# A change to a kernel

A Trainium2 kernel in Tile for eight cores. Each change is traced through the code before it is run; then its result is given, and at the end why.

## The inputs

From the reference program:

~~~python
kernel_name = 'mk_decoder_postln_d1_seqx_r4_565eb8'
~~~

The reference program's inputs, by name, type and shape, before any split over the cores:

~~~text
x: bfloat16 [8, 512, 256]
ctx_1024: bfloat16 [8, 512, 256]
L0_attn_Wq: bfloat16 [256, 256]
L0_attn_bq: bfloat16 [256]
L0_attn_Wk: bfloat16 [256, 64]
L0_attn_bk: bfloat16 [64]
L0_attn_Wv: bfloat16 [256, 64]
L0_attn_bv: bfloat16 [64]
L0_attn_Wo: bfloat16 [256, 256]
L0_attn_bo: bfloat16 [256]
L0_xattn_W_Q: bfloat16 [16, 256, 64]
L0_xattn_W_K: bfloat16 [16, 256, 64]
L0_xattn_W_V: bfloat16 [16, 256, 64]
L0_xattn_W_O: bfloat16 [16, 64, 256]
L0_xattn_b_Q: bfloat16 [16, 64]
L0_xattn_b_K: bfloat16 [16, 64]
L0_xattn_b_V: bfloat16 [16, 64]
L0_xattn_b_O: bfloat16 [256]
L0_ffn_gate_w: bfloat16 [256, 64]
L0_ffn_shared_gate_w: bfloat16 [256, 1]
L0_ffn_shared_gate_up_w: bfloat16 [256, 1024]
L0_ffn_shared_down_w: bfloat16 [512, 256]
L0_ffn_expert_gate_up_w: bfloat16 [64, 256, 256]
L0_ffn_expert_down_w: bfloat16 [64, 128, 256]
~~~

## The kernel

This version passes the check below.

~~~python
import numpy as np
import concourse.bass as bass
from concourse import mybir
BF = mybir.dt.bfloat16
F32 = mybir.dt.float32
I32 = mybir.dt.int32
AF = mybir.ActivationFunctionType
ALU = mybir.AluOpType
AX = mybir.AxisListType.X
GROUPS = [list(range(8))]
MAGIC = 12582912.0
_ALL = ("core_a", "core_b", "hbm")
DUMP = None
def input_shard_spec():
    return {
        "x": (_ALL, None, None),
        "ctx_1024": (_ALL, None, None),
        "L0_ffn_expert_gate_up_w": (_ALL, None, None),
        "L0_ffn_expert_down_w": (_ALL, None, None),
    }
def _constants():
    p = np.arange(128)
    ident = np.eye(128, dtype=np.float32)
    negge = -(p[:, None] >= p[None, :]).astype(np.float32)
    ones = np.ones((128, 128), np.float32)
    reset = np.ones((128, 8, 32), np.float32)
    reset[:, :, 0] = 0
    iolo = np.broadcast_to(np.arange(16)[:, None], (16, 8)).reshape(1, 128)
    iohi = np.broadcast_to(np.arange(8)[:, None], (8, 8)).reshape(1, 64)
    tval = np.broadcast_to(np.arange(32)[:, None], (32, 64)).reshape(1, 2048)
    dmask = (p[:, None] % 8 == np.arange(8)[None, :]).astype(np.float32)
    lomask = (p[:, None] // 8 == np.arange(16)[None, :]).astype(np.float32)
    e128 = np.broadcast_to((128 * np.arange(8))[:, None], (8, 32)).reshape(1, 256)
    own = 128 * np.arange(8)[None, :] + p[:, None] + 128
    pcol = p[:, None].astype(np.float32)
    parts = dict(ident=ident, negge=negge, ones=ones, dmask=dmask, lomask=lomask,
                 iolo=np.broadcast_to(iolo, (128, 128)), iohi=np.broadcast_to(iohi, (128, 64)),
                 tval=np.broadcast_to(tval, (128, 2048)))
    parts32 = dict(reset=reset.reshape(128, 256), e128=np.broadcast_to(e128, (128, 256)), own=own, pcol=pcol,
                   ident=ident)
    return parts, parts32
def kernel(tc, ins, outs):
    nc = tc.nc
    import ml_dtypes
    from contextlib import ExitStack
    V, S, G, T, SY = nc.vector, nc.scalar, nc.gpsimd, nc.tensor, nc.sync
    out = outs[0]
    I = lambda n: ins[n]
    with ExitStack() as es:
        cp = es.enter_context(tc.tile_pool(name="const", bufs=1))
        wk = es.enter_context(tc.tile_pool(name="work", bufs=2))
        att = ExitStack()
        apool = att.enter_context(tc.tile_pool(name="attn", bufs=1))
        cur = {"p": apool}
        keep = {"x2r", "x2b", "x2T", "gw", "sgu", "sdn", "egu", "edn", "zeros", "nhalf", "k16", "k32"}
        pp = att.enter_context(tc.tile_pool(name="probs", bufs=4))
        ps = es.enter_context(tc.tile_pool(name="ps_s", bufs=2, space=bass.MemoryType.PSUM))
        pa = es.enter_context(tc.tile_pool(name="ps_a", bufs=2, space=bass.MemoryType.PSUM))
        pm = es.enter_context(tc.tile_pool(name="ps_m", bufs=2, space=bass.MemoryType.PSUM))
        dr = es.enter_context(tc.tile_pool(name="dram", bufs=1, space=bass.MemoryType.DRAM))
        def ct(name, shape, dt=BF):
            return (cp if name in keep else cur["p"]).tile(shape, dt, name=name)
        def load(name, shape, src, dt=BF, eng=None):
            t = ct(name, shape, dt)
            (eng or SY).dma_start(out=t[:], in_=src)
            return t
        def dump(name, ap):
            if DUMP is not None:
                DUMP(nc, name, ap)
        c16, c32 = _constants()
        n16 = sum(v.shape[1] for v in c16.values())
        n32 = sum(v.shape[1] for v in c32.values())
        cat16 = np.concatenate([np.asarray(v, np.float32) for v in c16.values()], 1).astype(ml_dtypes.bfloat16)
        cat32 = np.concatenate([np.asarray(v, np.float32) for v in c32.values()], 1).astype(np.float32)
        keep.update({"gw", "zeros"})
        d16 = nc.inline_tensor(cat16, name="cat16")
        d32 = nc.inline_tensor(cat32, name="cat32")
        k16 = ct("k16", [128, n16])
        k32 = ct("k32", [128, n32], F32)
        x_sb = load("x_sb", [128, 4, 256], I("x")[:, :, :].rearrange("o (i p) h -> p (o i) h", p=128))
        S.dma_start(out=k16[:, 0:128], in_=d16[:, 0:128])
        wq = load("wq", [128, 2, 256], I("L0_attn_Wq")[:, :].rearrange("(a p) n -> p a n", p=128))
        wkk = load("wkk", [128, 2, 64], I("L0_attn_Wk")[:, :].rearrange("(a p) n -> p a n", p=128), eng=S)
        wv = load("wv", [128, 2, 64], I("L0_attn_Wv")[:, :].rearrange("(a p) n -> p a n", p=128), eng=S)
        K16, o = {}, 0
        for k, v in c16.items():
            K16[k] = k16[:, o:o + v.shape[1]]
            o += v.shape[1]
        K32, o = {}, 0
        for k, v in c32.items():
            K32[k] = k32[:, o:o + v.shape[1]]
            o += v.shape[1]
        ident = K16["ident"]
        br = ct("br", [32, 128])
        G.memset(br[:], 0.0)
        G.dma_start(out=br[0:4, :].rearrange("g (h c) -> g h c", c=32)[:, :, 0:16],
                    in_=I("L0_attn_bq")[:].rearrange("(h g d) -> g h d", h=4, g=4))
        G.dma_start(out=br[4:5, :].rearrange("g (h c) -> g h c", c=32)[:, :, 0:16],
                    in_=I("L0_attn_bk")[:].rearrange("(g h d) -> g h d", g=1, h=4))
        S.dma_start(out=br[5:13, :], in_=I("L0_xattn_b_Q")[:, :].rearrange("(a b) e -> a (b e)", b=2))
        S.dma_start(out=br[13:21, :], in_=I("L0_xattn_b_K")[:, :].rearrange("(a b) e -> a (b e)", b=2))
        wqp = ct("wqp", [128, 2, 4, 4, 32])
        G.memset(wqp[:].bitcast(mybir.dt.uint32), 0)
        wkp = ct("wkp", [128, 2, 4, 32])
        G.memset(wkp[:].bitcast(mybir.dt.uint32), 0)
        bv = load("bv", [128, 64], I("L0_attn_bv")[:].partition_broadcast(128), eng=G)
        kTp = ct("kTp", [128, 4, 512])
        G.memset(kTp[:].bitcast(mybir.dt.uint32), 0)
        KT = ct("KT", [128, 16, 512])
        c_sb = load("c_sb", [128, 4, 256], I("ctx_1024")[:, :, :].rearrange("o (i p) h -> p (o i) h", p=128))
        bo = load("bo", [128, 256], I("L0_attn_bo")[:].partition_broadcast(128), eng=G)
        WK = ct("WK", [128, 2, 16, 64])
        for a in range(2):
            SY.dma_start(out=WK[:, a], in_=I("L0_xattn_W_K")[:, a * 128:(a + 1) * 128, :].rearrange("h p e -> p h e"))
        wo = load("wo", [128, 2, 256], I("L0_attn_Wo")[:, :].rearrange("(a p) n -> p a n", p=128))
        WV = ct("WV", [128, 2, 16, 64])
        for a in range(2):
            SY.dma_start(out=WV[:, a], in_=I("L0_xattn_W_V")[:, a * 128:(a + 1) * 128, :].rearrange("h p e -> p h e"))
        bV = load("bV", [128, 1024], I("L0_xattn_b_V")[:, :].rearrange("h e -> (h e)").partition_broadcast(128), eng=G)
        WQ = ct("WQ", [128, 2, 16, 64])
        for a in range(2):
            SY.dma_start(out=WQ[:, a], in_=I("L0_xattn_W_Q")[:, a * 128:(a + 1) * 128, :].rearrange("h p e -> p h e"))
        for hf in range(2):
            G.memset(KT[64 - 64 * hf:128 - 64 * hf, :, :].rearrange("p (a b) k -> p a b k", b=2)[:, :, hf, :], 0.0)
        WO = load("WO", [128, 8, 256], I("L0_xattn_W_O")[:, :, :].rearrange("(a b) e d -> (b e) a d", b=2))
        bO = load("bO", [128, 256], I("L0_xattn_b_O")[:].partition_broadcast(128), eng=G)
        gw = ct("gw", [128, 2, 65])
        SY.dma_start(out=gw[:, :, 0:64], in_=I("L0_ffn_gate_w")[:, :].rearrange("(a p) n -> p a n", p=128))
        with nc.allow_non_contiguous_dma(reason="256 elements"):
            SY.dma_start(out=gw[:, :, 64:65], in_=I("L0_ffn_shared_gate_w")[:, :].rearrange("(a p) n -> p a n", p=128))
        sgu = load("sgu", [128, 2, 1024], I("L0_ffn_shared_gate_up_w")[:, :].rearrange("(a p) n -> p a n", p=128))
        sdn = load("sdn", [128, 4, 256], I("L0_ffn_shared_down_w")[:, :].rearrange("(a p) n -> p a n", p=128))
        SY.dma_start(out=k32[:], in_=d32[:, :])
        SY.dma_start(out=k16[:, 128:], in_=d16[:, 128:])
        egu = load("egu", [128, 8, 2, 256], I("L0_ffn_expert_gate_up_w")[:, :, :].rearrange("e (a p) n -> p e a n", p=128))
        edn = load("edn", [128, 8, 256], I("L0_ffn_expert_down_w")[:, :, :].rearrange("e p n -> p e n"))
        ydram = dr.tile([4096, 256], BF, name="ydram")
        xtab = dr.tile([4096, 256], BF, name="xtab")
        zeros = ct("zeros", [128, 2048])
        G.memset(zeros[:].bitcast(mybir.dt.uint32), 0)
        for j in range(4):
            SY.dma_start(out=ydram[:].rearrange("(j p r) h -> j p (r h)", j=4, p=128)[j], in_=zeros[:])
        nhalf = ct("nhalf", [128, 4], F32)
        G.memset(nhalf[:], -0.5)
        def transpose_in(src, name, split=False):
            dst = ct(name, [128, 2, 512])
            for a in range(2):
                t = pm.tile([128, 512], BF, name="m")
                for i in range(4):
                    T.transpose(t[:, i * 128:(i + 1) * 128], src[:, i, a * 128:(a + 1) * 128], ident)
                if split and a:
                    S.activation(out=dst[:, a, :], in_=t[:], func=AF.Copy)
                else:
                    V.tensor_copy(out=dst[:, a, :], in_=t[:])
            return dst
        xT = transpose_in(x_sb, "xT", True)
        bcols = ct("bcols", [128, 32], F32)
        t = pm.tile([128, 32], BF, name="m")
        T.transpose(t[:], br[:], ident[0:32, 0:32])
        V.tensor_copy(out=bcols[:], in_=t[:])
        for a in range(2):
            V.tensor_copy(out=wqp[:, a, :, :, 0:16], in_=wq[:, a, :].rearrange("p (h g d) -> p g h d", h=4, g=4))
        V.tensor_copy(out=wkp[:, :, :, 0:16], in_=wkk[:].rearrange("p a (h d) -> p a h d", h=4))
        t = pm.tile([128, 512], F32, name="m")
        for a in range(2):
            T.matmul(t[:], wkp[:, a, :, :], xT[:, a, :], start=a == 0, stop=a == 1)
        tk = t
        def kpad(h):
            r = slice(32 * h, 32 * h + 32)
            V.tensor_scalar(out=kTp[r, h, :], in0=tk[r, :], scalar1=bcols[r, 4:5], scalar2=None, op0=ALU.add)
        kpad(0)
        qT = ct("qT", [128, 4, 512])
        for g in range(4):
            t = pm.tile([128, 512], F32, name="m")
            for a in range(2):
                T.matmul(t[:], wqp[:, a, g, :, :], xT[:, a, :], start=a == 0, stop=a == 1)
            V.tensor_scalar(out=qT[:, g, :], in0=t[:], scalar1=bcols[:, g:g + 1], scalar2=None, op0=ALU.add)
            if g == 0:
                for h in range(1, 4):
                    kpad(h)
        va = ct("va", [128, 4, 4, 17])
        G.memset(va[:, :, :, 16:17], 1.0)
        t = pm.tile([128, 4, 64], F32, name="m")
        for kb in range(4):
            for a in range(2):
                T.matmul(t[:, kb, :], xT[:, a, kb * 128:(kb + 1) * 128], wv[:, a, :], start=a == 0, stop=a == 1)
        V.tensor_tensor(out=va[:, :, :, 0:16], in0=t[:].rearrange("p k (h d) -> p k h d", h=4),
                        in1=bv[:].rearrange("p (o h d) -> p o h d", o=1, h=4).to_broadcast([128, 4, 4, 16]), op=ALU.add)
        xb = ct("xb", [128, 4, 256], F32)
        for i in range(4):
            G.tensor_tensor(out=xb[:, i, :], in0=x_sb[:, i, :], in1=bo[:], op=ALU.add)
        def attn1(qh, fill):
            acc = [pa.tile([128, 272], F32, name="acc") for _ in range(2)]
            for g in range(4):
                for h in range(4):
                    st = ps.tile([128, 4, 256], F32, name="s")
                    for kb in range(4):
                        T.matmul(st[:, kb, :], kTp[:, h, kb * 128:(kb + 1) * 128], qT[:, g, qh * 256:(qh + 1) * 256], start=True, stop=True)
                    p = pp.tile([128, 4, 256], BF, name="p")
                    S.activation(out=p[:], in_=st[:], func=AF.Exp, scale=0.25)
                    c = (g * 4 + h) * 17
                    for q2 in range(2):
                        for kb in range(4):
                            T.matmul(acc[q2][:, c:c + 17], p[:, kb, q2 * 128:(q2 + 1) * 128], va[:, kb, h, :], start=kb == 0, stop=kb == 3)
                    for f in fill.get(g * 4 + h, ()):
                        f()
            return acc
        def layernorm(src, dsts, name):
            st = wk.tile([128, 6], F32, name=name + "_st")
            V.bn_stats(out=st[:], in_=src)
            mv = wk.tile([128, 2], F32, name=name + "_mv")
            V.bn_aggr(out=mv[:], in_=st[:])
            ve = wk.tile([128, 1], F32, name=name + "_ve")
            V.tensor_scalar(out=ve[:], in0=mv[:, 1:2], scalar1=1e-5, scalar2=None, op0=ALU.add)
            rs = wk.tile([128, 1], F32, name=name + "_rs")
            G.tensor_tensor(out=rs[:], in0=ve[:], in1=nhalf[:, 0:1], op=ALU.pow)
            for d in dsts:
                V.tensor_scalar(out=d, in0=src, scalar1=mv[:, 0:1], scalar2=rs[:], op0=ALU.subtract, op1=ALU.mult)
            return mv, rs
        x1r = ct("x1r", [128, 4, 256], F32)
        x1T = ct("x1T", [128, 2, 512])
        def post1(i, acc):
            for _ in range(1):
                a3 = acc[:].rearrange("p (h c) -> p h c", c=17)
                r = wk.tile([128, 16, 1], F32, name="r1")
                V.reciprocal(out=r[:], in_=a3[:, :, 16:17])
                z = wk.tile([128, 16, 16], BF, name="z1")
                V.tensor_tensor(out=z[:], in0=a3[:, :, 0:16], in1=r[:].to_broadcast([128, 16, 16]), op=ALU.mult)
                zf = z[:].rearrange("p h d -> p (h d)")
                t = pm.tile([128, 2, 128], BF, name="m")
                for a in range(2):
                    T.transpose(t[:, a, :], zf[:, a * 128:(a + 1) * 128], ident)
                zT = wk.tile([128, 2, 128], BF, name="zT1")
                V.tensor_copy(out=zT[:], in_=t[:])
                o_ = pm.tile([128, 256], F32, name="m")
                for a in range(2):
                    T.matmul(o_[:], zT[:, a, :], wo[:, a, :], start=a == 0, stop=a == 1)
                pre = wk.tile([128, 256], F32, name="pre")
                V.tensor_tensor(out=pre[:], in0=o_[:], in1=xb[:, i, :], op=ALU.add)
                x1b = wk.tile([128, 256], BF, name="x1b")
                mv, rs = layernorm(pre[:], [x1b[:]], "ln1")
                G.tensor_scalar(out=x1r[:, i, :], in0=pre[:], scalar1=mv[:, 0:1], scalar2=rs[:], op0=ALU.subtract, op1=ALU.mult)
                G.tensor_tensor(out=x1r[:, i, :], in0=x1r[:, i, :], in1=bO[:], op=ALU.add)
                t = pm.tile([128, 2, 128], BF, name="m")
                for a in range(2):
                    T.transpose(t[:, a, :], x1b[:, a * 128:(a + 1) * 128], ident)
                V.tensor_copy(out=x1T[:, :, i * 128:(i + 1) * 128], in_=t[:])
        cT = transpose_in(c_sb, "cT")
        VA = ct("VA", [128, 4, 16, 65])
        G.memset(VA[:, :, :, 64:65], 1.0)
        def kproj(hp):
            t = pm.tile([128, 512], F32, name="m")
            for a in range(2):
                T.matmul(t[:], WK[:, a, 2 * hp:2 * hp + 2, :], cT[:, a, :], start=a == 0, stop=a == 1)
            for h2 in range(2):
                r = slice(64 * h2, 64 * h2 + 64)
                V.tensor_scalar(out=KT[r, 2 * hp + h2, :], in0=t[r, :], scalar1=bcols[r, 13 + hp:14 + hp], scalar2=None, op0=ALU.add)
        def vproj(kb, hf):
            t = pm.tile([128, 512], F32, name="m")
            for a in range(2):
                T.matmul(t[:], cT[:, a, kb * 128:(kb + 1) * 128], WV[:, a, 8 * hf:8 * hf + 8, :], start=a == 0, stop=a == 1)
            V.tensor_tensor(out=VA[:, kb, 8 * hf:8 * hf + 8, 0:64], in0=t[:].rearrange("p (h e) -> p h e", e=64),
                            in1=bV[:, hf * 512:(hf + 1) * 512].rearrange("p (h e) -> p h e", e=64), op=ALU.add)
        QT = ct("QT", [128, 8, 512])
        def qproj(q0, n, part):
            m = 512 // n
            t = pm.tile([128, m, n], F32, name="m")
            for j in range(m):
                hp = part * m + j
                for a in range(2):
                    T.matmul(t[:, j, :], WQ[:, a, 2 * hp:2 * hp + 2, :], x1T[:, a, q0:q0 + n], start=a == 0, stop=a == 1)
            V.tensor_tensor(out=QT[:, part * m:part * m + m, q0:q0 + n], in0=t[:],
                            in1=bcols[:, 5 + part * m:5 + part * m + m].rearrange("p (j o) -> p j o", o=1).to_broadcast([128, m, n]), op=ALU.add)
        Z2 = ct("Z2", [128, 4, 16, 64])
        def attn2(tiles, fill):
            base_q = tiles[0] * 128
            span = 128 * len(tiles)
            pieces, o = [], 0
            for kb in range(tiles[-1] + 1):
                q0 = max(0, kb * 128 - base_q)
                pieces.append((kb, q0, span - q0, o))
                o += span - q0
            nt = len(tiles)
            per = 2 // nt
            for grp in range(8 // per):
                acc = pa.tile([128, nt, 2 * per, 65], F32, name="acc")
                for hp in range(per * grp, per * grp + per):
                    st = ps.tile([128, 2, 512], F32, name="s")
                    p = pp.tile([128, 2, 512], BF, name="p")
                    for h2 in range(2):
                        for kb, q0, n, c in pieces:
                            T.matmul(st[:, h2, c:c + n], KT[:, 2 * hp + h2, kb * 128:(kb + 1) * 128],
                                     QT[:, hp, base_q + q0:base_q + q0 + n], start=True, stop=True)
                    S.activation(out=p[:, :, 0:o], in_=st[:, :, 0:o], func=AF.Exp, scale=0.125)
                    for kb, q0, n, c in pieces:
                        d = kb * 128 - base_q
                        if d >= 0:
                            b = c + d - q0
                            G.affine_select(out=p[:, :, b:b + 128], in_=p[:, :, b:b + 128], pattern=[[0, 2], [1, 128]],
                                            compare_op=ALU.is_ge, fill=0.0, base=0, channel_multiplier=-1)
                    for h2 in range(2):
                        hl = (hp % per) * 2 + h2
                        for n_, i in enumerate(tiles):
                            for kb, q0, n, c in pieces[:i + 1]:
                                b = c + n_ * 128 - q0
                                T.matmul(acc[:, n_, hl, :], p[:, h2, b:b + 128], VA[:, kb, 2 * hp + h2, :], start=kb == 0, stop=kb == i)
                    for f in fill.get(hp, ()):
                        f()
                r = wk.tile([128, nt, 2 * per, 1], F32, name="r2")
                V.reciprocal(out=r[:], in_=acc[:, :, :, 64:65])
                V.tensor_tensor(out=Z2[:, tiles[0]:tiles[0] + nt, 2 * per * grp:2 * per * grp + 2 * per, :], in0=acc[:, :, :, 0:64],
                                in1=r[:].to_broadcast([128, nt, 2 * per, 64]), op=ALU.mult)
        x2r = ct("x2r", [128, 4, 256], F32)
        x2b = ct("x2b", [128, 4, 256])
        x2T = ct("x2T", [128, 2, 512])
        def post2(i):
            for _ in range(1):
                zf = Z2[:, i, :, :].rearrange("p h e -> p (h e)")
                t = pm.tile([128, 8, 128], BF, name="m")
                for a in range(8):
                    T.transpose(t[:, a, :], zf[:, a * 128:(a + 1) * 128], ident)
                zT = wk.tile([128, 8, 128], BF, name="zT2")
                V.tensor_copy(out=zT[:], in_=t[:])
                o_ = pm.tile([128, 256], F32, name="m")
                for a in range(8):
                    T.matmul(o_[:], zT[:, a, :], WO[:, a, :], start=a == 0, stop=a == 7)
                pre = wk.tile([128, 256], F32, name="pre")
                V.tensor_tensor(out=pre[:], in0=o_[:], in1=x1r[:, i, :], op=ALU.add)
                layernorm(pre[:], [x2b[:, i, :], x2r[:, i, :]], "ln1")
                t = pm.tile([128, 2, 128], BF, name="m")
                for a in range(2):
                    T.transpose(t[:, a, :], x2b[:, i, a * 128:(a + 1) * 128], ident)
                V.tensor_copy(out=x2T[:, :, i * 128:(i + 1) * 128], in_=t[:])
        from functools import partial as P_
        f0 = {2 * i + 1: [P_(kproj, i)] for i in range(8)}
        acc = attn1(0, f0)
        vs = [(kb, hf) for kb in range(4) for hf in range(2)]
        f1 = {0: [P_(post1, 0, acc[0])], 1: [P_(post1, 1, acc[1])]}
        for i, v in enumerate(vs):
            f1[3 + i] = [P_(vproj, *v)]
        for i in range(4):
            f1[11 + i] = [P_(qproj, 0, 256, i)]
        acc = attn1(1, f1)
        f2 = {0: [P_(post1, 2, acc[0])], 1: [P_(post1, 3, acc[1])]}
        for i in range(2):
            f2[4 + i] = [P_(qproj, 256, 128, i)]
            f2[6 + i] = [P_(qproj, 384, 128, i)]
        attn2([0, 1], f2)
        attn2([2], {1: [P_(post2, 0)], 4: [P_(post2, 1)]})
        attn2([3], {1: [P_(post2, 2)]})
        post2(3)
        dump("x2", x2r[:])
        att.close()
        cur["p"] = es.enter_context(tc.tile_pool(name="moe", bufs=1, reuse_waits="tile"))
        lg = pa.tile([128, 4, 65], F32, name="acc")
        for i in range(4):
            for a in range(2):
                T.matmul(lg[:, i, :], x2T[:, a, i * 128:(i + 1) * 128], gw[:, a, :], start=a == 0, stop=a == 1)
        m8 = ct("m8", [128, 4, 8], F32)
        for i in range(4):
            V.max(out=m8[:, i, :], in_=lg[:, i, 0:64])
        lm = ct("lm", [128, 4, 64], F32)
        V.tensor_tensor(out=lm[:], in0=lg[:, :, 0:64], in1=m8[:, :, 0:1].to_broadcast([128, 4, 64]), op=ALU.subtract)
        ex = ct("ex", [128, 4, 64], F32)
        S.activation(out=ex[:], in_=lm[:], func=AF.Exp)
        mk = ct("mk", [128, 4, 64], F32)
        V.tensor_tensor(out=mk[:], in0=lg[:, :, 0:64], in1=m8[:, :, 7:8].to_broadcast([128, 4, 64]), op=ALU.is_ge)
        V.tensor_tensor(out=ex[:], in0=ex[:], in1=mk[:], op=ALU.mult)
        sm = ct("sm", [128, 4, 1], F32)
        V.tensor_reduce(out=sm[:], in_=ex[:], axis=AX, op=ALU.add)
        V.reciprocal(out=sm[:], in_=sm[:])
        V.tensor_tensor(out=ex[:], in0=ex[:], in1=sm[:].to_broadcast([128, 4, 64]), op=ALU.mult)
        wen = ct("wen", [128, 4, 64], F32)
        V.scalar_tensor_tensor(out=wen[:], in0=mk[:], scalar=-1.0, in1=ex[:], op0=ALU.add, op1=ALU.add)
        sgl = ct("sgl", [128, 4, 1], F32)
        V.tensor_copy(out=sgl[:], in_=lg[:, :, 64:65])
        wT = ct("wT", [64, 512], F32)
        t = pm.tile([64, 512], F32, name="m")
        for i in range(4):
            T.transpose(t[:, i * 128:(i + 1) * 128], wen[:, i, :], K32["ident"])
        V.tensor_copy(out=wT[:], in_=t[:])
        wr = ct("wr", [8, 8, 512], F32)
        with tc.collective(replica_groups=GROUPS, shared_outs=[wr[:], xtab[:]], sems=2) as cc:
            n1 = cc.remote_dma_broadcast_einops(wr[:], wT[:], remote_sem=cc.sems[0], rearrange="R (S e) t -> S e R t")
            n2 = cc.remote_dma_broadcast_einops(xtab[:].rearrange("(r p i) h -> r p (i h)", r=8, p=128),
                                                x2b[:].rearrange("p i h -> p (i h)"), remote_sem=cc.sems[1], repeat="R p f -> S R p f")
            cc.wait_inc(cc.sems[0], n1, acquire=[wr[:]])
            cc.wait_inc(cc.sems[1], n2, acquire=[xtab[:]])
        act_s = ct("act_s", [128, 4, 512])
        for f in range(4):
            st = ps.tile([128, 2, 512], F32, name="s")
            for u in range(2):
                for a in range(2):
                    T.matmul(st[:, u, :], sgu[:, a, u * 512 + f * 128:u * 512 + (f + 1) * 128], x2T[:, a, :], start=a == 0, stop=a == 1)
            sg = wk.tile([128, 512], F32, name="sg")
            S.activation(out=sg[:], in_=st[:, 0, :], func=AF.Silu)
            V.tensor_tensor(out=act_s[:, f, :], in0=st[:, 1, :], in1=sg[:], op=ALU.mult)
        sgs = ct("sgs", [128, 4, 1], F32)
        S.activation(out=sgs[:], in_=sgl[:], func=AF.Sigmoid)
        base = ct("base", [128, 4, 256], F32)
        for i in range(4):
            t = pm.tile([128, 256], F32, name="m")
            for f in range(4):
                T.matmul(t[:], act_s[:, f, i * 128:(i + 1) * 128], sdn[:, f, :], start=f == 0, stop=f == 3)
            V.scalar_tensor_tensor(out=base[:, i, :], in0=t[:], scalar=sgs[:, i, :], in1=x2r[:, i, :], op0=ALU.mult, op1=ALU.add)
        dump("base", base[:])
        wt = pa.tile([128, 32, 8], F32, name="acc")
        for q in range(32):
            T.transpose(wt[:, q, :], wr[:, q // 4, (q % 4) * 128:(q % 4 + 1) * 128], K32["ident"][0:8, 0:8])
        wb = ct("wb", [128, 32, 8])
        V.tensor_copy(out=wb[:], in_=wt[:])
        mask = ct("mask", [128, 8, 32])
        V.tensor_scalar(out=mask[:], in0=wt[:].rearrange("p q e -> p e q"), scalar1=0.0, scalar2=None, op0=ALU.is_ge)
        mflat = mask[:].rearrange("p e q -> p (e q)")
        cu = pm.tile([128, 2, 256], F32, name="m")
        T.matmul(cu[:, 0, :], K16["ones"], mflat, start=True, stop=True)
        T.matmul(cu[:, 1, :], K16["negge"], mflat, start=True, stop=True)
        sc = ct("sc", [128, 256], F32)
        V.tensor_tensor_scan(out=sc[:], data0=K32["reset"], data1=cu[:, 0, :], initial=0.0, op0=ALU.mult, op1=ALU.add)
        pos = ct("pos", [128, 8, 32], F32)
        pf = pos[:].rearrange("p e q -> p (e q)")
        V.tensor_tensor(out=pf, in0=cu[:, 1, :], in1=sc[:], op=ALU.add)
        V.scalar_tensor_tensor(out=pf, in0=mflat, scalar=-4096.0, in1=pf, op0=ALU.mult, op1=ALU.add)
        V.tensor_scalar(out=pf, in0=pf, scalar1=4096.0, scalar2=None, op0=ALU.add)
        hi = ct("hi", [128, 8, 32], F32)
        hf_ = hi[:].rearrange("p e q -> p (e q)")
        V.tensor_scalar(out=hf_, in0=pf, scalar1=-7.5, scalar2=0.0625, op0=ALU.add, op1=ALU.mult)
        hb = ct("hb", [128, 32, 8])
        V.tensor_scalar(out=hf_, in0=hf_, scalar1=MAGIC, scalar2=MAGIC, op0=ALU.add, op1=ALU.subtract)
        V.tensor_copy(out=hb[:], in_=hi[:].rearrange("p e q -> p q e"))
        lob = ct("lob", [128, 32, 8])
        V.scalar_tensor_tensor(out=lob[:], in0=hi[:].rearrange("p e q -> p q e"), scalar=-16.0,
                               in1=pos[:].rearrange("p e q -> p q e"), op0=ALU.mult, op1=ALU.add)
        key = ct("key", [128, 8, 32], F32)
        kf = key[:].rearrange("p e q -> p (e q)")
        V.tensor_scalar(out=kf, in0=pf, scalar1=128.0, scalar2=8192.0, op0=ALU.is_ge, op1=ALU.mult)
        V.tensor_tensor(out=kf, in0=kf, in1=pf, op=ALU.add)
        V.tensor_tensor(out=kf, in0=kf, in1=K32["e128"], op=ALU.add)
        L = ct("L", [128, 32], F32)
        V.tensor_reduce(out=L[:], in_=key[:].rearrange("p e q -> p q e"), axis=AX, op=ALU.min)
        eh = ct("eh", [128, 32], F32)
        V.tensor_scalar(out=eh[:], in0=L[:], scalar1=-63.5, scalar2=1.0 / 128, op0=ALU.add, op1=ALU.mult)
        V.tensor_scalar(out=eh[:], in0=eh[:], scalar1=MAGIC, scalar2=MAGIC, op0=ALU.add, op1=ALU.subtract)
        chh = ct("chh", [128, 32], F32)
        V.scalar_tensor_tensor(out=chh[:], in0=eh[:], scalar=-128.0, in1=L[:], op0=ALU.mult, op1=ALU.add)
        hv = ct("hv", [128, 2, 32, 8])
        V.tensor_scalar(out=hv[:, 0, :, :], in0=eh[:].rearrange("p (q o) -> p q o", o=1).to_broadcast([128, 32, 8]),
                        scalar1=1.0, scalar2=None, op0=ALU.add)
        V.tensor_copy(out=hv[:, 1, :, :], in_=chh[:].rearrange("p (q o) -> p q o", o=1).to_broadcast([128, 32, 8]))
        ohl = ct("ohl", [128, 32, 16, 8])
        V.tensor_tensor(out=ohl[:], in0=lob[:].rearrange("p q (o e) -> p q o e", o=1).to_broadcast([128, 32, 16, 8]),
                        in1=K16["iolo"].rearrange("p (o l e) -> p o l e", o=1, l=16).to_broadcast([128, 32, 16, 8]), op=ALU.is_equal)
        oh = ct("oh", [128, 32, 8, 8])
        V.tensor_tensor(out=oh[:], in0=hb[:].rearrange("p q (o e) -> p q o e", o=1).to_broadcast([128, 32, 8, 8]),
                        in1=K16["iohi"].rearrange("p (o l e) -> p o l e", o=1, l=8).to_broadcast([128, 32, 8, 8]), op=ALU.is_equal)
        rhs = ct("rhs", [128, 5, 32, 64])
        of = oh[:].rearrange("p q l e -> p (q l e)")
        S.activation(out=rhs[:, 0].rearrange("p q f -> p (q f)"), in_=of, func=AF.Copy, scale=K32["pcol"])
        V.tensor_tensor(out=rhs[:, 1].rearrange("p q f -> p (q f)"), in0=of, in1=K16["tval"], op=ALU.mult)
        for v, src in ((2, wb[:]), (3, hv[:, 0]), (4, hv[:, 1])):
            V.tensor_tensor(out=rhs[:, v].rearrange("p q (l e) -> p q l e", l=8), in0=oh[:],
                            in1=src.rearrange("p q (o e) -> p q o e", o=1).to_broadcast([128, 32, 8, 8]), op=ALU.mult)
        ix = pm.tile([128, 5, 8, 8], F32, name="m")
        for q in range(32):
            T.matmul(ix[:].rearrange("p v l e -> p v (l e)"), ohl[:, q], rhs[:, :, q, :], start=q == 0, stop=q == 31)
        dm = ct("dm", [128, 40, 8], F32)
        V.tensor_tensor(out=dm[:], in0=ix[:].rearrange("p v l e -> p (v l) e"),
                        in1=K16["dmask"].rearrange("p (o e) -> p o e", o=1).to_broadcast([128, 40, 8]), op=ALU.mult)
        red = ct("red", [128, 40, 1], F32)
        V.tensor_reduce(out=red[:], in_=dm[:], axis=AX, op=ALU.add)
        lh2 = ct("lh2", [128, 40, 16])
        V.tensor_tensor(out=lh2[:], in0=red[:].to_broadcast([128, 40, 16]),
                        in1=K16["lomask"].rearrange("p (o l) -> p o l", o=1).to_broadcast([128, 40, 16]), op=ALU.mult)
        mt = pm.tile([128, 5, 8], F32, name="m")
        for v in range(5):
            T.matmul(mt[:, v, :], lh2[:, v * 8:(v + 1) * 8, :], K16["dmask"], start=True, stop=True)
        meta = ct("meta", [128, 5, 8], F32)
        V.tensor_copy(out=meta[:], in_=mt[:])
        dump("meta", meta[:])
        rr = ct("rr", [128, 8], F32)
        V.tensor_scalar(out=rr[:], in0=meta[:, 1, :], scalar1=-1.5, scalar2=0.25, op0=ALU.add, op1=ALU.mult)
        V.tensor_scalar(out=rr[:], in0=rr[:], scalar1=MAGIC, scalar2=MAGIC, op0=ALU.add, op1=ALU.subtract)
        V.scalar_tensor_tensor(out=rr[:], in0=rr[:], scalar=508.0, in1=meta[:, 1, :], op0=ALU.mult, op1=ALU.add)
        V.scalar_tensor_tensor(out=rr[:], in0=meta[:, 0, :], scalar=4.0, in1=rr[:], op0=ALU.mult, op1=ALU.add)
        rowi = ct("rowi", [128, 8], I32)
        V.tensor_copy(out=rowi[:], in_=rr[:])
        hc = ct("hc", [128, 8], F32)
        V.scalar_tensor_tensor(out=hc[:], in0=meta[:, 3, :], scalar=128.0, in1=meta[:, 4, :], op0=ALU.mult, op1=ALU.add)
        ish = ct("ish", [128, 8], F32)
        V.tensor_tensor(out=ish[:], in0=hc[:], in1=K32["own"], op=ALU.is_equal)
        V.scalar_tensor_tensor(out=ish[:], in0=ish[:], scalar=-65536.0, in1=rr[:], op0=ALU.mult, op1=ALU.add)
        V.tensor_scalar(out=ish[:], in0=ish[:], scalar1=65536.0, scalar2=None, op0=ALU.add)
        scat = ct("scat", [128, 8], I32)
        V.tensor_copy(out=scat[:], in_=ish[:])
        dump("rowi", rowi[:])
        dump("scat", scat[:])
        io = ct("io", [128, 1024], mybir.dt.int16)
        G.iota(io[:], pattern=[[1, 1024]], base=128, channel_multiplier=0, allow_small_or_imprecise_dtypes=True)
        cmb = ct("cmb", [128, 8, 1024])
        xs = ct("xs", [128, 8, 256])
        xsT = ct("xsT", [128, 8, 2, 128])
        oe = ct("oe", [128, 8, 256])
        for e in range(8):
            G.indirect_dma_start(out=xs[:, e, :], out_offset=None, in_=xtab[:],
                                 in_offset=bass.IndirectOffsetOnAxis(ap=rowi[:, e:e + 1], axis=0))
        for e in range(8):
            V.tensor_scalar(out=cmb[:, e, 0:128 * (e + 1)], in0=io[:, 0:128 * (e + 1)], scalar1=hc[:, e:e + 1], scalar2=meta[:, 2, e:e + 1],
                            op0=ALU.is_equal, op1=ALU.mult)
        for eg in range(2):
            gps = ps.tile([128, 2, 4, 128], F32, name="s")
            for e4 in range(4):
                e = eg * 4 + e4
                t = pm.tile([128, 2, 128], BF, name="m")
                for a in range(2):
                    T.transpose(t[:, a, :], xs[:, e, a * 128:(a + 1) * 128], ident)
                V.tensor_copy(out=xsT[:, e], in_=t[:])
                for u in range(2):
                    for a in range(2):
                        T.matmul(gps[:, u, e4, :], egu[:, e, a, u * 128:(u + 1) * 128], xsT[:, e, a, :], start=a == 0, stop=a == 1)
            sg = wk.tile([128, 512], F32, name="sg")
            S.activation(out=sg[:], in_=gps[:, 0].rearrange("p e c -> p (e c)"), func=AF.Silu)
            ac = wk.tile([128, 4, 128], BF, name="ac")
            V.tensor_tensor(out=ac[:].rearrange("p e c -> p (e c)"), in0=gps[:, 1].rearrange("p e c -> p (e c)"), in1=sg[:], op=ALU.mult)
            for e4 in range(4):
                e = eg * 4 + e4
                t = pm.tile([128, 256], F32, name="m")
                T.matmul(t[:], ac[:, e4, :], edn[:, e, :], start=True, stop=True)
                S.activation(out=oe[:, e, :], in_=t[:], func=AF.Copy)
        yh = ct("yh", [128, 8, 256])
        scs = []
        for h in range(7, -1, -1):
            t = pa.tile([128, 256], F32, name="acc")
            for e in range(h, 8):
                T.matmul(t[:], cmb[:, e, h * 128:(h + 1) * 128], oe[:, e, :], start=e == h, stop=e == 7)
            V.tensor_copy(out=yh[:, h, :], in_=t[:])
            sc_ = G.indirect_dma_start(out=ydram[:], out_offset=bass.IndirectOffsetOnAxis(ap=scat[:, h:h + 1], axis=0),
                                       in_=yh[:, h, :], in_offset=None, bounds_check=4095, oob_is_err=False)
            for q in scs:
                tc.declare_no_dep(sc_.ins, q.ins, reason="rows are disjoint")
            scs.append(sc_)
        ya = ct("ya", [128, 8, 2, 2, 256])
        yin = ydram[:].rearrange("(s p i) h -> (s p) (i h)", s=8, p=128)
        with tc.collective(replica_groups=GROUPS, shared_outs=[ya[:]], sems=2) as cc:
            ns = []
            for j in range(2):
                ns.append(cc.remote_dma_broadcast_einops(ya[:, :, j].rearrange("p r i h -> p r (i h)"), yin[:, j * 512:(j + 1) * 512],
                                                         remote_sem=cc.sems[j], rearrange="R (S p) f -> S p R f"))
                for q in scs:
                    tc.add_manual_dep(cc.last_trigger.ins, q.ins.name,
                                      mybir.DependencyInfo(mybir.DependencyClass.Sync, mybir.DependencyReason.DATA), reason="scattered rows")
            for j in range(2):
                cc.wait_inc(cc.sems[j], ns[j], acquire=[ya[:, :, j]])
        fin = ct("fin", [128, 2, 2, 256])
        fall = ct("fall", [128, 8, 2, 2, 256])
        fsem = []
        for j in range(2):
            t = pa.tile([128, 512], F32, name="acc")
            for r in range(8):
                T.matmul(t[:], ident, ya[:, r, j].rearrange("p i h -> p (i h)"), start=r == 0, stop=r == 7)
            bj = base[:, 2 * j:2 * j + 2, :]
            V.tensor_tensor(out=bj, in0=t[:].rearrange("p (i h) -> p i h", i=2), in1=bj, op=ALU.add)
            st = wk.tile([128, 2, 6], F32, name="l3s")
            mv = wk.tile([128, 2, 2], F32, name="l3m")
            for i in range(2):
                V.bn_stats(out=st[:, i], in_=bj[:, i, :])
                V.bn_aggr(out=mv[:, i], in_=st[:, i])
            ve = wk.tile([128, 2, 1], F32, name="l3v")
            V.tensor_scalar(out=ve[:], in0=mv[:, :, 1:2], scalar1=1e-5, scalar2=None, op0=ALU.add)
            rs = wk.tile([128, 2, 1], F32, name="l3r")
            G.tensor_tensor(out=rs[:], in0=ve[:], in1=nhalf[:, 0:2].rearrange("p (i o) -> p i o", o=1), op=ALU.pow)
            for i in range(2):
                V.tensor_scalar(out=fin[:, j, i], in0=bj[:, i, :], scalar1=mv[:, i, 0:1], scalar2=rs[:, i], op0=ALU.subtract, op1=ALU.mult)
        with tc.collective(replica_groups=GROUPS, shared_outs=[fall[:]], sems=2) as cc:
            ns = []
            for j in range(2):
                ns.append(cc.remote_dma_broadcast_einops(fall[:, :, j].rearrange("p r i h -> p r (i h)"), fin[:, j].rearrange("p i h -> p (i h)"),
                                                         remote_sem=cc.sems[j], repeat="R p f -> S p R f"))
            for j in range(2):
                cc.wait_inc(cc.sems[j], ns[j], acquire=[fall[:, :, j]])
        for j in range(2):
            for r in range(8):
                (SY if r % 2 else S).dma_start(out=out[r].rearrange("(j i p) h -> j p i h", p=128, i=2)[j], in_=fall[:, r, j])
~~~

## The check

Each version is built for the chip and then run in the instruction-level simulator with its race detector on. The run must end, and the outputs must be finite and agree with the reference within bounds. A version can fail by a data race, a semaphore race, a deadlock, NaN or inf, wrong values, a read of memory that it has not written, or a refusal by the build. The simulator fills memory that was never written with NaN and refuses most reads of bytes that still belong to an earlier tile. Tile gives a tile its slot at its first write; tiles of one tag take their slots in the order in which the code first writes them, while other ready work may be reordered; a deadlock over slots is found when the kernel is built.

## Change 1, to the kernel above

~~~diff
--- before.py
+++ after.py
@@ -11,6 +11,7 @@
 MAGIC = 12582912.0
 _ALL = ("core_a", "core_b", "hbm")
 DUMP = None
+PRIO = 120
 def input_shard_spec():
     return {
         "x": (_ALL, None, None),
@@ -189,20 +190,27 @@
         xb = ct("xb", [128, 4, 256], F32)
         for i in range(4):
             G.tensor_tensor(out=xb[:, i, :], in0=x_sb[:, i, :], in1=bo[:], op=ALU.add)
-        def attn1(qh, fill):
-            acc = [pa.tile([128, 272], F32, name="acc") for _ in range(2)]
+        def attn1(tiles, fill):
+            nq = 128 * len(tiles)
+            nh = 2 // len(tiles)
+            q0 = tiles[0] * 128
+            acc = [pa.tile([128, 272], F32, name="acc") for _ in tiles]
             for g in range(4):
-                for h in range(4):
-                    st = ps.tile([128, 4, 256], F32, name="s")
-                    for kb in range(4):
-                        T.matmul(st[:, kb, :], kTp[:, h, kb * 128:(kb + 1) * 128], qT[:, g, qh * 256:(qh + 1) * 256], start=True, stop=True)
-                    p = pp.tile([128, 4, 256], BF, name="p")
-                    S.activation(out=p[:], in_=st[:], func=AF.Exp, scale=0.25)
-                    c = (g * 4 + h) * 17
-                    for q2 in range(2):
-                        for kb in range(4):
-                            T.matmul(acc[q2][:, c:c + 17], p[:, kb, q2 * 128:(q2 + 1) * 128], va[:, kb, h, :], start=kb == 0, stop=kb == 3)
-                    for f in fill.get(g * 4 + h, ()):
+                for h0 in range(0, 4, nh):
+                    with tc.high_priority(offset=PRIO):
+                        st = ps.tile([128, nh, 4, nq], F32, name="s")
+                        for h in range(nh):
+                            for kb in range(4):
+                                T.matmul(st[:, h, kb, :], kTp[:, h0 + h, kb * 128:(kb + 1) * 128], qT[:, g, q0:q0 + nq], start=True, stop=True)
+                        p = pp.tile([128, nh, 4, nq], BF, name="p")
+                        S.activation(out=p[:], in_=st[:], func=AF.Exp, scale=0.25)
+                        for h in range(nh):
+                            c = (g * 4 + h0 + h) * 17
+                            for q2 in range(len(tiles)):
+                                for kb in range(4):
+                                    T.matmul(acc[q2][:, c:c + 17], p[:, h, kb, q2 * 128:(q2 + 1) * 128], va[:, kb, h0 + h, :],
+                                             start=kb == 0, stop=kb == 3)
+                    for f in fill.get((g * 4 + h0) // nh, ()):
                         f()
             return acc
         def layernorm(src, dsts, name):
@@ -210,10 +218,8 @@
             V.bn_stats(out=st[:], in_=src)
             mv = wk.tile([128, 2], F32, name=name + "_mv")
             V.bn_aggr(out=mv[:], in_=st[:])
-            ve = wk.tile([128, 1], F32, name=name + "_ve")
-            V.tensor_scalar(out=ve[:], in0=mv[:, 1:2], scalar1=1e-5, scalar2=None, op0=ALU.add)
             rs = wk.tile([128, 1], F32, name=name + "_rs")
-            G.tensor_tensor(out=rs[:], in0=ve[:], in1=nhalf[:, 0:1], op=ALU.pow)
+            G.scalar_tensor_tensor(out=rs[:], in0=mv[:, 1:2], scalar=1e-5, in1=nhalf[:, 0:1], op0=ALU.add, op1=ALU.pow)
             for d in dsts:
                 V.tensor_scalar(out=d, in0=src, scalar1=mv[:, 0:1], scalar2=rs[:], op0=ALU.subtract, op1=ALU.mult)
             return mv, rs
@@ -238,8 +244,7 @@
                 pre = wk.tile([128, 256], F32, name="pre")
                 V.tensor_tensor(out=pre[:], in0=o_[:], in1=xb[:, i, :], op=ALU.add)
                 x1b = wk.tile([128, 256], BF, name="x1b")
-                mv, rs = layernorm(pre[:], [x1b[:]], "ln1")
-                G.tensor_scalar(out=x1r[:, i, :], in0=pre[:], scalar1=mv[:, 0:1], scalar2=rs[:], op0=ALU.subtract, op1=ALU.mult)
+                layernorm(pre[:], [x1b[:], x1r[:, i, :]], "ln1")
                 G.tensor_tensor(out=x1r[:, i, :], in0=x1r[:, i, :], in1=bO[:], op=ALU.add)
                 t = pm.tile([128, 2, 128], BF, name="m")
                 for a in range(2):
@@ -285,6 +290,7 @@
             for grp in range(8 // per):
                 acc = pa.tile([128, nt, 2 * per, 65], F32, name="acc")
                 for hp in range(per * grp, per * grp + per):
+                  with tc.high_priority(offset=PRIO):
                     st = ps.tile([128, 2, 512], F32, name="s")
                     p = pp.tile([128, 2, 512], BF, name="p")
                     for h2 in range(2):
@@ -304,8 +310,8 @@
                             for kb, q0, n, c in pieces[:i + 1]:
                                 b = c + n_ * 128 - q0
                                 T.matmul(acc[:, n_, hl, :], p[:, h2, b:b + 128], VA[:, kb, 2 * hp + h2, :], start=kb == 0, stop=kb == i)
-                    for f in fill.get(hp, ()):
-                        f()
+                  for f in fill.get(hp, ()):
+                    f()
                 r = wk.tile([128, nt, 2 * per, 1], F32, name="r2")
                 V.reciprocal(out=r[:], in_=acc[:, :, :, 64:65])
                 V.tensor_tensor(out=Z2[:, tiles[0]:tiles[0] + nt, 2 * per * grp:2 * per * grp + 2 * per, :], in0=acc[:, :, :, 0:64],
@@ -333,21 +339,16 @@
                 V.tensor_copy(out=x2T[:, :, i * 128:(i + 1) * 128], in_=t[:])
         from functools import partial as P_
         f0 = {2 * i + 1: [P_(kproj, i)] for i in range(8)}
-        acc = attn1(0, f0)
-        vs = [(kb, hf) for kb in range(4) for hf in range(2)]
-        f1 = {0: [P_(post1, 0, acc[0])], 1: [P_(post1, 1, acc[1])]}
-        for i, v in enumerate(vs):
-            f1[3 + i] = [P_(vproj, *v)]
-        for i in range(4):
-            f1[11 + i] = [P_(qproj, 0, 256, i)]
-        acc = attn1(1, f1)
-        f2 = {0: [P_(post1, 2, acc[0])], 1: [P_(post1, 3, acc[1])]}
-        for i in range(2):
-            f2[4 + i] = [P_(qproj, 256, 128, i)]
-            f2[6 + i] = [P_(qproj, 384, 128, i)]
-        attn2([0, 1], f2)
-        attn2([2], {1: [P_(post2, 0)], 4: [P_(post2, 1)]})
-        attn2([3], {1: [P_(post2, 2)]})
+        a01 = attn1([0, 1], f0)
+        vs = [P_(vproj, kb, hf) for kb in range(4) for hf in range(2)]
+        a2 = attn1([2], {0: [P_(post1, 0, a01[0])], 1: [P_(post1, 1, a01[1])], 2: vs[0:1], 3: vs[1:2], 4: vs[2:3], 5: vs[3:4]})
+        q01 = [P_(qproj, 0, 256, i) for i in range(4)]
+        a3 = attn1([3], {0: q01[0:1], 1: q01[1:2], 2: [P_(post1, 2, a2[0])], 3: q01[2:3], 4: q01[3:4], 5: vs[4:5], 6: vs[5:6]})
+        q2 = [P_(qproj, 256, 128, i) for i in range(2)]
+        q3 = [P_(qproj, 384, 128, i) for i in range(2)]
+        attn2([0, 1], {0: [P_(post1, 3, a3[0])], 1: vs[6:7], 2: vs[7:8], 3: q2[0:1], 4: q2[1:2]})
+        attn2([2], {0: q3[0:1], 1: q3[1:2], 2: [P_(post2, 0)], 5: [P_(post2, 1)]})
+        attn2([3], {2: [P_(post2, 2)]})
         post2(3)
         dump("x2", x2r[:])
         att.close()
~~~

### Trace

1. The diff, in order.
- `PRIO = 120` is a new module constant.
- `attn1` takes a list of tiles. It touches tag `acc` (pool `ps_a`), tag `s` (`ps_s`), tag `p` (`probs`), and reads `kTp`, `qT`, `va`. The loop body sits in `tc.high_priority(offset=PRIO)`.
- `layernorm` drops tile `ve` and uses one `G.scalar_tensor_tensor` for the add and the power.
- `post1` lets `layernorm` write `x1r[:, i, :]` on V in place of a G instruction.
- `attn2` wraps its inner body in the priority block and dedents the fill loop.
- The driver now calls `attn1` for [0,1], [2], [3] and moves the fills.

2. Shapes in `attn1`. For [0,1]: nq=256, nh=1, q0=0, and `st` is [128,1,4,256] fp32, 4096 bytes, two banks. For [2]: nq=128, nh=2, q0=256, and `st` is [128,2,4,128], again 4096 bytes. For [3], q0=384. PSUM use stays 2×2 + 2 + 2 = 8 banks. Does a score matmul cross a bank? With nh=2, `st[:, h, kb, :]` starts at h·2048 + kb·512 and spans 512 bytes, so h=1, kb=3 ends at 4096. With nh=1, kb=1 covers 1024–2047 and kb=2 starts at 2048. None crosses. Each is a closed start/stop group read only after it is written.

3. Columns of `acc`, nh=2. Trip g=0,h0=0 writes c=0 and 17; g=2,h0=2 gives heads 10 and 11, c=170 and 187; g=3,h0=2 gives heads 14 and 15, c=238 and 255, ending at 272. `post1` reads 16×17 columns, so every one is written. `p[:, h, kb, q2 * 128:(q2 + 1) * 128]` with q2=0 only fits nq=128. `va[:, kb, h0 + h, :]` and `kTp[:, h0 + h, ...]` carry the same head, and `qT[:, g, q0:q0 + nq]` the matching group.

4. Accumulation groups in one bank: could two be open together? The PSUM page of the Trainium skill says a later `first_mm` clears an open group's bits in the same bank and quadrants. In the code, kb is innermost, so each group of four ends before the next column starts. All writers of one `acc` tile are TensorE, whose matmuls the tensor-engine page states start and complete in program order. The remaining question is whether the scheduler could permute them. Same-bank writes to one tile are tracked. The groups stay sequential.

5. Slots of tag `acc`, two of them. a01[0] and a01[1] take both. Trip 0 of `attn1([2], ...)` must first write a2's tile, but the readers of a01[0] are in `post1(0)`, which is emitted after that trip. Is that a cycle? `post1(0)` needs a01[0] complete, slots of `m` and `work`, `wo`, `xb` and `bO`; it needs nothing from a2. Its last rivals for `m` are the `kproj` tiles, freed by V. While a2's matmuls lack a slot, `post1(0)` is ready work. Raised priority does not make a blocked instruction ready. `st` (2 slots) and `p` (4 slots) can fill up, but `post1` uses neither. So a01[0] frees and a2 proceeds.

6. Next slots. a3 needs the slot of a01[1], whose `post1(1)` is fill 1 of [2], already traced. `attn2([0,1])` group 0 needs a2's slot, released by `post1(2)` at fill 2 of [3], traced earlier. Group 1 needs a3's slot; `post1(3)` is fill 0, run after hp=0 and before group 1's tile is written. Group 2 needs group 0's slot, released by its own reciprocal and Z2 write. No cycle appears.

7. Fill keys. `(g * 4 + h0) // nh` gives 0..15 for nh=1, so f0's 1,3,...,15 all fire. For nh=2 it gives 0..7: [2] uses 0..5, [3] uses 0..6. `attn2` uses hp 0..7; all listed keys are at most 5. The dedented `for f in fill.get(hp, ())` stands level with `with`, inside the hp loop, so it runs once per hp.

8. Is each produced value traced before its reader?
- VA: vs[0:4] (kb 0,1) in [2]; vs[4], vs[5] (kb 2) in [3]; vs[6], vs[7] (kb 3) at hp 1,2 of `attn2([0,1])`. That call reads kb 0,1; `attn2([2])` reads up to kb 2; `attn2([3])` up to kb 3. All eight are written in time.
- QT 0:256: four parts at 0,1,3,4 of [3], after `post1(0)` and `post1(1)` wrote x1T there.
- QT 256:384: parts 0,1 at hp 3,4 of `attn2([0,1])`, after `post1(2)`, before `attn2([2])`.
- QT 384:512: at hp 0,1 of `attn2([2])`, after `post1(3)`, before `attn2([3])`.
- Z2 tiles 0,1 are complete before `post2(0)` and `post2(1)`; tile 2 before `post2(2)` at hp 2 of `attn2([3])`; tile 3 before the final `post2(3)`.

The priority block moves instructions earlier, yet the recorded read-after-write edges still hold them back.

9. `G.scalar_tensor_tensor(out=rs[:], in0=mv[:, 1:2], scalar=1e-5, in1=nhalf[:, 0:1], op0=ALU.add, op1=ALU.pow)`. The value is (var + 1e-5)^(-0.5), the same as the two removed instructions. All operands are [128,1] fp32 in SBUF, so the rule that GpSimd cannot touch PSUM is kept. `nhalf` is memset before any use. `ALU.pow` with a tensor exponent already runs on G in `G.tensor_tensor`. Whether the builder accepts this two-op form on G is not printed; the Trainium skill does not say. That is residual risk. The neighbours are V's `bn_aggr` and V's subtract/multiply, both cross-engine edges on `mv` and `rs`. `ve` had no other reader.

10. `layernorm(pre[:], [x1b[:], x1r[:, i, :]], "ln1")` writes x1r on V as fp32, then G adds bO in place; `post2` reads it. The result equals the old sequence, and the V-to-G edge is a tile dependency. Nothing still uses the removed names `mv, rs` in `post1`.

11. Does `high_priority` reach something outside dependency tracking, such as collectives or the scatter? Both blocks lie within `attn1` and `attn2`, before `att.close()`. Diagonal `affine_select` writes to `p` still precede the matmuls that read those columns. SBUF does not grow: `p` stays 2 KiB per slot and `ln1_ve` goes away.

12. Weighing. Nothing traced leads to a race, a cycle, an unwritten read or a changed value. The riskiest access is a2's write into the `acc` slot of a01[0] before `post1(0)` is traced; it is closed by the `post1(0)` fill depending on nothing of a2. The leftover doubt is builder acceptance of the fused G instruction and of `tc.high_priority`. The forecast is a pass.

Verdict before the run: it passes the check (chance of passing: 82 in 100).

### Result

The version was refused by the build.

~~~text
ValueError: I-594: Engine Pool is invalid for TensorScalarPtr instruction. Must be DVE. A scalar_tensor_tensor runs only on the Vector engine (DVE), and the compiler refuses the program. Use nc.vector.scalar_tensor_tensor
~~~

## Trying a fix

Step 9 left open whether G accepts the two-op form. I-594 answers: Engine Pool is G, and the refused TensorScalarPtr is the new `G.scalar_tensor_tensor` line in `layernorm`, allowed only on DVE. The repair must compute (var + 1e-5)^(-0.5) legally; the V add and G power had already passed there before.

~~~diff
--- before.py
+++ after.py
@@ -220,5 +220,7 @@
             V.bn_aggr(out=mv[:], in_=st[:])
             rs = wk.tile([128, 1], F32, name=name + "_rs")
-            G.scalar_tensor_tensor(out=rs[:], in0=mv[:, 1:2], scalar=1e-5, in1=nhalf[:, 0:1], op0=ALU.add, op1=ALU.pow)
+            ve = wk.tile([128, 1], F32, name=name + "_ve")
+            V.tensor_scalar(out=ve[:], in0=mv[:, 1:2], scalar1=1e-5, scalar2=None, op0=ALU.add)
+            G.tensor_tensor(out=rs[:], in0=ve[:], in1=nhalf[:, 0:1], op=ALU.pow)
             for d in dsts:
                 V.tensor_scalar(out=d, in0=src, scalar1=mv[:, 0:1], scalar2=rs[:], op0=ALU.subtract, op1=ALU.mult)
~~~

No `scalar_tensor_tensor` is left on G, and both restored instructions are forms the starting kernel passed with. The tag `ln1_ve` returns with two slots, space the starting kernel also had, and each tile has one reader. The remaining risk is a second fault hidden by the refusal: a slot deadlock over `acc` under `tc.high_priority`, or a misplaced fill. Steps 5 to 8 of the trace speak against both, so a pass is likely. Chance of passing: 88 in 100.

The patched version passed the check.

The run confirms that the build accepts the three restored lines and that the check passes; the patched version was not run on a chip. The patch cures the fault for the check, since the refused instruction is gone. It gives up the fusion of the add and the power on Pool and brings back `ve`. The priority blocks, the tile lists, the moved fills and the V write of `x1r` all stay. The printed code shows no other place to mend.

## Why change 1 failed

The deciding rule comes from the build's message: a `scalar_tensor_tensor` is legal on the Vector engine only. Shape, dtype and memory play no part in it. Before the change these lines were protected because the add ran as `V.tensor_scalar` and Pool kept only the power, as `G.tensor_tensor`; every `scalar_tensor_tensor` of that kernel, such as those for `wen`, `base` and `lob`, was issued on `V`.

On a chip. The build refuses this version, so no program exists and nothing reaches a chip.

The trace in hindsight. Step 9 reached the right line and let it go. It checked value, memory and the ALU operation, then leaned on "`ALU.pow` with a tensor exponent already runs on G in `G.tensor_tensor`". That shows the operation is accepted on Pool in another instruction; it says nothing of `scalar_tensor_tensor` there. The step named the doubt, yet step 12 filed it as leftover and forecast a pass.

The printed code gave a warning, though not the rule: the new `scalar_tensor_tensor` was the first on `G`.

The bank, column and slot counts of steps 2, 3, 5, 6 and 8 hold, and the patched version keeps those lines and passed.

To carry over. When a change issues an instruction on an engine that has not run that instruction before in the kernel, by fusing others or by moving it there, check that it is legal on that engine; an ALU operation accepted there in another instruction does not show it.
